# Rework of the output phase: cosine product, combined-row add and mean steps moved between ScalarE, GpSimd DMA and VectorE

A Trainium2 kernel in raw Bass, reviewed for correctness before it was run.

## The reference

~~~python
import numpy as np
import jax
import jax.numpy as jnp
def _softmax(x, axis=-1):
    return jax.nn.softmax(x, axis=axis)
def _gelu(x):
    return jax.nn.gelu(x, approximate=True)
def _silu(x):
    return jax.nn.silu(x)
def _sigmoid(x):
    return jax.nn.sigmoid(x)
def _layernorm(x, axis=-1, eps=1e-05):
    m = jnp.mean(x, axis=axis, keepdims=True)
    v = jnp.var(x, axis=axis, keepdims=True)
    return (x - m) / jnp.sqrt(v + eps)
def _scatter_add(tgt, idx, src, axis=0):
    return tgt.at[idx].add(src)
def _segment_sum(src, seg, n):
    return jax.ops.segment_sum(src, seg, n)
kernel_name = 'mk_gnn_resnorm_d1_gnn_r8_f0331b'
def setup_inputs(seed: int=0):
    np.random.seed(seed)
    _w = jnp.asarray
    def _rec_inputs():
        import jax
        import jax.numpy as jnp
        _gk = jax.random.key(seed)
        x = -0.0002117 + 1 * jax.random.normal(jax.random.fold_in(_gk, 1), (6250, 512), jnp.float32)
        _s = jax.random.randint(jax.random.fold_in(_gk, 2), (50000,), 0, 6250, jnp.int32)
        _d = jax.random.randint(jax.random.fold_in(_gk, 3), (50000,), 0, 6250, jnp.int32)
        _loop = jnp.arange(6250, dtype=jnp.int32)
        src = jnp.concatenate([_s, _d, _loop])
        dst = jnp.concatenate([_d, _s, _loop])
        _o = jnp.argsort(dst, stable=True)
        src = src[_o]
        dst = dst[_o]
        return (x, src, dst)
    x, src, dst = _rec_inputs()
    def _L0_gnn_setup():
        import jax, jax.numpy as jnp
        import numpy as np
        N, D = (6250, 512)
        E = 50000
        P_POW, M_SCALE, EPS = (2, 2, 1e-10)
        def _layer_norm(x, gamma, beta, eps=1e-05):
            mu = jnp.mean(x, axis=-1, keepdims=True)
            var = jnp.mean(jnp.square(x - mu), axis=-1, keepdims=True)
            return (x - mu) * jax.lax.rsqrt(var + eps) * gamma + beta
        def _former(Q, V):
            Q = jax.nn.relu(_layer_norm(Q, 1.0, 0.0))
            H = jnp.sum(Q, axis=1, keepdims=True) ** P_POW
            m = (jnp.max(H) - jnp.min(H)) * M_SCALE
            H = jnp.pi / (2.0 * m) * H
            cosQ = Q * jnp.cos(H)
            sinQ = Q * jnp.sin(H)
            out = cosQ @ (cosQ.T @ V) + sinQ @ (sinQ.T @ V)
            norm = cosQ @ jnp.sum(cosQ, axis=0)[:, None] + sinQ @ jnp.sum(sinQ, axis=0)[:, None] + EPS
            return out / norm
        def _gcn(x, edge_index, Wg, bg):
            loop = jnp.arange(N, dtype=edge_index.dtype)
            src = jnp.concatenate([edge_index[0], loop])
            dst = jnp.concatenate([edge_index[1], loop])
            deg = jax.ops.segment_sum(jnp.ones_like(src, dtype=x.dtype), dst, num_segments=N)
            dinv = jax.lax.rsqrt(jnp.maximum(deg, 1e-12))
            coef = (dinv[src] * dinv[dst])[:, None]
            xw = x @ Wg
            return jax.ops.segment_sum(xw[src] * coef, dst, num_segments=N) + bg
        key = jax.random.key(seed)
        ks = jax.random.split(key, 10)
        s = 1.0 / np.sqrt(D)
        return {'x': jax.random.normal(ks[0], (N, D), dtype=jnp.float32), 'edge_index': jax.random.randint(ks[1], (2, E), 0, N, dtype=jnp.int64), 'Wq': jax.random.uniform(ks[2], (D, D), jnp.float32, -s, s), 'bq': jax.random.uniform(ks[3], (D,), jnp.float32, -s, s), 'Wv': jax.random.uniform(ks[4], (D, D), jnp.float32, -s, s), 'bv': jax.random.uniform(ks[5], (D,), jnp.float32, -s, s), 'Wg': jax.random.uniform(ks[6], (D, D), jnp.float32, -s, s), 'bg': jax.random.uniform(ks[7], (D,), jnp.float32, -s, s), 'gamma': jnp.ones((D,), jnp.float32), 'beta': jnp.zeros((D,), jnp.float32)}
    _L0_gnn_all = _L0_gnn_setup()
    _L0_gnn_in = {k: v for k, v in _L0_gnn_all.items() if k in ('Wq', 'bq', 'Wv', 'bv', 'Wg', 'bg', 'gamma', 'beta')}
    del _L0_gnn_all
    return {'x': x, 'src': src, 'dst': dst, 'L0_gnn_Wq': _L0_gnn_in['Wq'], 'L0_gnn_bq': _L0_gnn_in['bq'], 'L0_gnn_Wv': _L0_gnn_in['Wv'], 'L0_gnn_bv': _L0_gnn_in['bv'], 'L0_gnn_Wg': _L0_gnn_in['Wg'], 'L0_gnn_bg': _L0_gnn_in['bg'], 'L0_gnn_gamma': _L0_gnn_in['gamma'], 'L0_gnn_beta': _L0_gnn_in['beta']}
def reference(x, src, dst, L0_gnn_Wq, L0_gnn_bq, L0_gnn_Wv, L0_gnn_bv, L0_gnn_Wg, L0_gnn_bg, L0_gnn_gamma, L0_gnn_beta):
    import jax
    import jax.numpy as jnp
    def _L0_gnn_ref(x, edge_index, Wq, bq, Wv, bv, Wg, bg, gamma, beta):
        import jax, jax.numpy as jnp
        import numpy as np
        N, D = (6250, 512)
        E = 50000
        P_POW, M_SCALE, EPS = (2, 2, 1e-10)
        def _layer_norm(x, gamma, beta, eps=1e-05):
            mu = jnp.mean(x, axis=-1, keepdims=True)
            var = jnp.mean(jnp.square(x - mu), axis=-1, keepdims=True)
            return (x - mu) * jax.lax.rsqrt(var + eps) * gamma + beta
        def _former(Q, V):
            Q = jax.nn.relu(_layer_norm(Q, 1.0, 0.0))
            H = jnp.sum(Q, axis=1, keepdims=True) ** P_POW
            m = (jnp.max(H) - jnp.min(H)) * M_SCALE
            H = jnp.pi / (2.0 * m) * H
            cosQ = Q * jnp.cos(H)
            sinQ = Q * jnp.sin(H)
            out = cosQ @ (cosQ.T @ V) + sinQ @ (sinQ.T @ V)
            norm = cosQ @ jnp.sum(cosQ, axis=0)[:, None] + sinQ @ jnp.sum(sinQ, axis=0)[:, None] + EPS
            return out / norm
        def _gcn(x, edge_index, Wg, bg):
            loop = jnp.arange(N, dtype=edge_index.dtype)
            src = jnp.concatenate([edge_index[0], loop])
            dst = jnp.concatenate([edge_index[1], loop])
            deg = jax.ops.segment_sum(jnp.ones_like(src, dtype=x.dtype), dst, num_segments=N)
            dinv = jax.lax.rsqrt(jnp.maximum(deg, 1e-12))
            coef = (dinv[src] * dinv[dst])[:, None]
            xw = x @ Wg
            return jax.ops.segment_sum(xw[src] * coef, dst, num_segments=N) + bg
        Q = jax.nn.relu(x @ Wq + bq)
        V = x @ Wv + bv
        out = _former(Q, V) + _gcn(x, edge_index, Wg, bg) + V
        out = _layer_norm(out, gamma, beta)
        out = jax.nn.relu(out)
        return out
    edge_index = jnp.stack([src, dst])
    x = _layernorm(x + _L0_gnn_ref(x, edge_index, L0_gnn_Wq, L0_gnn_bq, L0_gnn_Wv, L0_gnn_bv, L0_gnn_Wg, L0_gnn_bg, L0_gnn_gamma, L0_gnn_beta), axis=-1)
    return x
_drawn_inputs = setup_inputs
def setup_inputs(seed=0):
    import zlib
    import numpy as np
    out = dict(_drawn_inputs(seed))
    spreads = {'L0_gnn_gamma': (1.0, 0.2), 'L0_gnn_beta': (0.0, 0.1)}
    factors = {}
    for name, (base, spread) in spreads.items():
        noise = np.random.default_rng([zlib.crc32(name.encode()), seed]).standard_normal(out[name].shape)
        drawn = base * np.exp(spread * noise) if base else spread * noise
        out[name] = jnp.asarray(drawn.astype(out[name].dtype))
    for name, factor in factors.items():
        out[name] = (out[name] * factor).astype(out[name].dtype)
    return out
~~~

## The kernel before

This version passed the check below.

Parts that the change does not touch are left out, as marked.

~~~python
from contextlib import ExitStack
import numpy as np
import concourse.bass as bass
from concourse import mybir
F32 = mybir.dt.float32
F32R = mybir.dt.float32r
BF16 = mybir.dt.bfloat16
I32 = mybir.dt.int32
U32 = mybir.dt.uint32
U16 = mybir.dt.uint16
ALU = mybir.AluOpType
ACT = mybir.ActivationFunctionType
AX = mybir.AxisListType
P = 128
LEAD = 18
BIG = 4096.0
PI = float(np.pi)
TURN_HI = 6.28125
TURN_MID = float(np.float32(2 * np.pi - 6.28125))
TURN_LO = float(2 * np.pi - 6.28125 - TURN_MID)
ROUND = 12582912.0
HALF_PI = float(np.float32(np.pi / 2))
# ... lines 23 to 26 left out
def build_layer(nc, x, src, dst, Wq, bq, Wv, bv, Wg, bg, gamma, beta, out):
    N, D = x.shape
    E = src.shape[0]
    B = D // P
    TILES = -(-N // P)
    FULL = N // P
    TAIL = N - FULL * P
    CHUNKS = -(-E // P)
    GROUPS = -(-CHUNKS // P)
    HIST = -(-CHUNKS // TILES)
    PER_TILE = 18
    RING = 9
    SPLIT = 3
    AHEAD = 12
    LAY_OUT = 11
    COLS = GROUPS * P
    LN_EPS = 1e-5
    NORM_EPS = 1e-10
    QV_STEPS, COS_STEPS, SIN_STEPS, OUT_STEPS = 3, 6, 6, 3
    QV_LOOPS, COS_LOOPS, SIN_LOOPS = FULL // 3, FULL // 6, FULL // 6
    OUT_LOOPS = FULL // 3
    COS_SEQ = QV_LOOPS + 1
    SIN_SEQ = COS_SEQ + COS_LOOPS
    OUT_SEQ = SIN_SEQ + SIN_LOOPS
    assert B == 4 and TAIL and FULL == 48 and OUT_SEQ + OUT_LOOPS == TILES
    assert HIST * TILES <= COLS and CHUNKS + PER_TILE <= COLS and PER_TILE % RING == 0
    table = nc.dram_tensor("scaled_g", [TILES * P, D], F32).ap()
    values = nc.dram_tensor("values", [TILES * P, D], F32).ap()
    combined = nc.dram_tensor("gcn_plus_values", [TILES * P, D], F32).ap()
    turned_x = nc.dram_tensor("turned_x", [TILES * P, 2 * D], F32).ap()
    ctx = ExitStack()
    with ctx:
        def sb(name, shape, dt):
            return ctx.enter_context(nc.sbuf_tensor(name, shape, dt))
        def sem(name):
            return ctx.enter_context(nc.semaphore(name))
        def bank(name):
            return ctx.enter_context(nc.psum_tensor(name, [P, D], F32))
# ... lines 65 to 126 left out
        HALF = (-(-HIST // 2), HIST // 2)
        mod_hot = [stage[:, 2:6, :].rearrange("p a d -> p (a d)")[:, h * HALF[0] * 64:(h + 1) * HALF[0] * 64]
                   .bitcast(BF16).rearrange("p (c j) -> p c j", j=P) for h in range(2)]
        DIVW = TILES + 1
# ... lines 131 to 143 left out
        def tile_of(ap, t, w=D):
            return ap[:, t * w:(t + 1) * w] if isinstance(t, int) else ap[:, bass.ds(t * w, w)]
        def dram_rows(ap, t, r):
            return ap[t * P:t * P + r, :] if isinstance(t, int) else ap[bass.ds(t * P, r), :]
        def column(ap, c):
            return ap[:, c:c + 1] if isinstance(c, int) else ap[:, bass.ds(c, 1)]
        s = {}
        for name in (
            "setup_done", "pads_set", "dst_loaded", "src_loaded", "bias_loaded", "g_x_turned",
            "g_scaled", "table_written", "own_added", "own_loaded", "combined_stored",
            "combine_loaded", "m_split", "v_kept", "q_biased", "rows_bias_loaded",
            "moment_split", "o_turned", "consts_set", "columns_ready", "chunk_indexed", "extra_indexed",
            "chunk_rounded", "chunk_summed", "extra_landed", "extra_summed", "raw_rounded",
            "g_summed", "g_x_hi", "g_kept", "degrees_kept", "root_taken", "extra_rounded",
            "gcn_combined", "q_summed", "q_rect", "q_stats", "q_root", "q_scaled",
            "q_kept", "angle_ready", "cos_sin_ready", "m_summed", "m_hi", "moment_ready",
            "moment_hi", "sums_kept", "sums_turned", "cs_rounded", "o_products", "o_hi", "o_norm_ready", "o_stats1", "o_squared1", "o_squared2",
            "o_final", "o_scaled2", "dve_chain", "edges_f", "ident_ready", "raw_split",
            "edges_turned", "edges_kept", "limits_ready", "limits_turned", "ranges_ready",
            "ranges_turned", "schedule_ready", "dst_staged", "bins_used", "bins_ready", "g_x_split",
            "degrees_summed", "dinv_ready", "chunk_hot", "chunk_split",
            "extra_split", "gcn_summed", "v_summed", "spread_step", "extremes_turned",
            "factor_spread", "cs_split", "o_split", "o_normed", "o_root1", "o_stats2",
            "o_root2", "variance_linked", "factors_linked", "norm_linked", "mix_linked",
            "affine_linked", "o_factors_linked", "g_raw_loaded", "q_raw_loaded", "v_raw_loaded",
        ):
            s[name] = sem(name)
        landed = [sem(f"row_landed{n}") for n in range(RING)]
        g_x_loaded = [sem(f"g_x_loaded{n}") for n in range(2)]
        x_loaded = [sem(f"x_loaded{n}") for n in range(3)]
        xt_stored = [sem(f"xt_stored{n}") for n in range(4)]
        v_stored = [sem(f"v_stored{n}") for n in range(3)]
        mv_loaded = [sem(f"mv_loaded{n}") for n in range(2)]
        ox_loaded = [sem(f"ox_loaded{n}") for n in range(2)]
        oc_loaded = [sem(f"oc_loaded{n}") for n in range(4)]
        o_stored = [sem(f"o_stored{n}") for n in range(4)]
        block = ctx.enter_context(nc.Block())
        def wait_apart(eng, semaphore, value):
            value = eng.to_reg(value) if not isinstance(value, int) else value
            eng.wait_ge(s["setup_done"], 1)
            eng.wait_ge(semaphore, value)
        def surplus_of(eng, seq):
            return eng.value_load(column(schedule, seq + 2 * TILES), min_val=0, max_val=CHUNKS - 1)
        def surplus_range(eng, seq):
# ... lines 188 to 193 left out
        def after_last(n):
            return isinstance(n, int) and n > FULL
        def in_flight(k, i, steps, span):
            for back in (1, 0):
                for j in range(steps):
# ... lines 199 to 202 left out
        def _(sp):
# ... lines 204 to 214 left out
            def g_load(n, t, r):
                sp.wait_ge(s["g_x_turned"], freed(t, 2))
                sp.dma_start(stage[0:r, n, :], dram_rows(x, t, r)).then_inc(g_x_loaded[n], 16)
            def raw_load(raw, weight, arrived):
                sp.dma_start(raw, weight.rearrange("(k p) n -> p k n", p=P)).then_inc(s[arrived], 16)
# ... lines 220 to 238 left out
            def x_load(t, j):
                sp.wait_ge(s["q_summed"], freed(t, QV_STEPS))
                both = plain(operands[:, 0:6, :]).rearrange("p (l n) d -> p l n d", l=2)[:, :, j, :]
                sp.dma_start(both, xt_view(t)).then_inc(x_loaded[j], 16)
# ... lines 243 to 247 left out
            for t in range(0, TILES):
                sp.wait_ge(s["g_scaled"], t + 1)
                sp.dma_start(dram_rows(table, t, P), tile_of(nodes, t)).then_inc(s["table_written"], 16)
            sp.wait_ge(s["table_written"], 16 * TILES)
            def own_load(seq):
                sp.wait_ge(s["own_added"], freed(seq, 1))
                sp.dma_start(own_rows[:, :], dram_rows(table, seq, P)).then_inc(s["own_loaded"], 16)
            def combine_load(seq):
                sp.wait_ge(s["combined_stored"], seq * 16)
                sp.dma_start(combine[:, :], dram_rows(values, seq, P)).then_inc(s["combine_loaded"], 16)
            def v_is_stored(i):
                sp.wait_ge(v_stored[0], i * 16 + 16)
# ... lines 260 to 275 left out
            def v_load(g, slot, t):
                sp.wait_ge(s["m_split"], freed(g, 2))
                sp.dma_start(stage[:, slot, :], dram_rows(values, t, P)).then_inc(mv_loaded[slot], 16)
            def v_loads(sweep, loops, steps, seq0):
                for i in range(0, loops):
# ... lines 281 to 288 left out
            sp.dma_start(bias[:, 1, :], row(bg)).then_inc(s["rows_bias_loaded"], 16)
            sp.dma_start(bias[:, 0, :], row(gamma)).then_inc(s["rows_bias_loaded"], 16)
            v_load(0, 0, 0)
            v_loads(0, COS_LOOPS, COS_STEPS, COS_SEQ)
            v_load(TILES, 1, 0)
            v_loads(1, SIN_LOOPS, SIN_STEPS, SIN_SEQ)
            sp.wait_ge(s["moment_split"], 8)
            sp.dma_start(bias[:, 1, :], row(beta)).then_inc(s["rows_bias_loaded"], 16)
            def out_loads(n, r):
                sp.wait_ge(o_stored[n % 4], n // 4 * 16)
                sp.wait_ge(s["combined_stored"], n * 16 + 16)
                sp.dma_start(stage[:, 2 + n % 4, :], dram_rows(combined, n, P)).then_inc(oc_loaded[n % 4], 16)
                sp.wait_ge(s["o_stats2"], freed(n, 2))
                sp.dma_start(stage[0:r, n % 2, :], dram_rows(x, n, r)).then_inc(ox_loaded[n % 2], 16)
            def out_round(i):
                own_load(i + OUT_SEQ)
                for j in range(OUT_STEPS):
                    if j == 1:
                        combine_load(i + OUT_SEQ)
                    out_loads(i * OUT_STEPS + j, P)
            for i in range(0, OUT_LOOPS):
                out_round(i)
            out_loads(FULL, TAIL)
            for n in range(4):
                sp.wait_ge(o_stored[n], 16 * len(range(n, TILES, 4)))
        @block.gpsimd
        def _(pool):
# ... lines 316 to 337 left out
            def lay_out(seq):
# ... lines 339 to 341 left out
                if seq >= 2:
                    pool.wait_ge(s["chunk_hot"], done(chunk_number(seq - 2, PER_TILE - 1)))
                pool.tensor_copy(dst_slots[:, at:at + PER_TILE], dst_cols[:, bass.ds(first, PER_TILE)])\
                    .then_inc(s["dst_staged"], 1)
                if seq >= 2:
                    pool.wait_ge(s["chunk_rounded"], done(chunk_number(seq - 2, PER_TILE - 1)))
                pool.tensor_copy(index_slots[:, at:at + PER_TILE], src_cols[:, bass.ds(first, PER_TILE)])\
                    .then_inc(s["chunk_indexed"], 1)
                return surplus
            def gather_tile(seq, surplus):
                at = seq % 2 * PER_TILE
                pool.wait_ge(s["chunk_indexed"], done(seq))
                following = None
                for k in range(PER_TILE):
                    if k == LAY_OUT and seq + 1 < TILES:
                        following = lay_out(seq + 1)
                    if exists(chunk_number(seq, k) - RING):
                        pool.wait_ge(s["chunk_summed"], freed(chunk_number(seq, k), RING))
                    pool.indirect_dma_start(
                        out=plain(row_ring[k % RING]), out_offset=None, in_=table,
                        in_offset=bass.IndirectOffsetOnAxis(ap=index_slots[:, at + k:at + k + 1], axis=0)
                    ).then_inc(landed[k % RING], 16)
                with pool.If(surplus > 0):
                    first, end = surplus_range(pool, seq)
                    with pool.Fori(first + PER_TILE, end) as c:
                        had = pool.snap(extras_done)
                        wait_apart(pool, s["extra_summed"], had + LEAD)
                        pool.tensor_copy(extra_index[:, :], column(src_cols, c))\
                            .then_inc(s["extra_indexed"], 1)
                        wait_apart(pool, s["extra_indexed"], had + (1 + LEAD))
                        pool.indirect_dma_start(
                            out=plain(extra_row[:, :]), out_offset=None, in_=table,
                            in_offset=bass.IndirectOffsetOnAxis(ap=extra_index[:, :], axis=0)
                        ).then_inc(s["extra_landed"], 16)
                        pool.reg_add(extras_done, extras_done, 1)
                return following
            surplus = lay_out(0)
            for seq in range(0, TILES):
                surplus = gather_tile(seq, surplus)
        @block.scalar
        def _(act):
            for name in ("g_x_hi", "g_kept", "chunk_rounded", "q_rect", "q_root",
                         "q_kept", "m_hi", "o_hi", "o_root1", "o_root2", "o_scaled2"):
                act.sem_inc(s[name], LEAD)
            extras_done = act.alloc_register("act_extras")
            act.reg_mov(extras_done, 0)
            def round_weight(n, name, hi):
                act.wait_ge(s[name], 16)
                act.copy(hi, raws[n]).then_inc(s["raw_rounded"], 1)
            round_weight(0, "g_raw_loaded", g_hi)
            def g_step(t, n, r):
                turned = banks[1 + n][:, :].rearrange("p (b c) -> p b c", c=P)[:, :, 0:r]
                x_hi = operands[:, t % 4, :].rearrange("p (b c) -> p b c", c=P)[:, :, 0:r]
                act.wait_ge(s["g_x_turned"], done(t))
                act.wait_ge(s["g_summed"], freed(t, 4))
                act.wait_ge(xt_stored[t % 4], t // 4 * 16)
                act.copy(x_hi, turned).then_inc(s["g_x_hi"], 1)
# ... lines 399 to 421 left out
            def chunk(seq, k):
                n = chunk_number(seq, k)
                act.wait_ge(landed[k % RING], seq * (16 * PER_TILE // RING) + 16 * (k // RING + 1))
                act.wait_ge(s["chunk_summed"], freed(n, SPLIT))
                act.copy(hi_ring[k % SPLIT], plain(row_ring[k % RING])).then_inc(s["chunk_rounded"], 1)
            def extra_chunks(seq, surplus):
                with act.If(surplus > 0):
# ... lines 429 to 435 left out
            def store_combined(seq):
                if exists(seq):
                    act.wait_ge(s["gcn_combined"], done(seq))
                    act.dma_start(dram_rows(combined, seq, P), combine[:, :]).then_inc(s["combined_stored"], 16)
            def v_store(t, j):
                act.wait_ge(s["v_kept"], done(t))
                act.dma_start(dram_rows(values, t, P), stage[:, 3 + j, :]).then_inc(v_stored[j], 16)
            def q_rectify(t):
                q = tile_of(nodes, t)
                act.wait_ge(s["q_biased"], done(t))
                act.activation(q, q, ACT.Relu).then_inc(s["q_rect"], 1)
            def q_root(t, j):
                act.wait_ge(s["q_stats"], done(t))
                act.activation(stats[:, j, 2:3], stats[:, j, 1:2], ACT.Sqrt, bias=ln_eps).then_inc(s["q_root"], 1)
            def q_normalise(t, j):
                q = tile_of(nodes, t)
                act.wait_ge(s["q_scaled"], done(t))
                act.activation(q, q, ACT.Relu, scale=stats[:, j, 3:4], bias=stats[:, j, 4:5],
                               accum_out=column(row_sum, t)).then_inc(s["q_kept"], 1)
            def qv_round(i):
                for k in range(PER_TILE):
# ... lines 457 to 477 left out
            def m_round(sweep, g, slot, before, t):
                f_hi, v_hi = operands[:, 4 * slot, :], operands[:, 4 * slot + 2, :]
                act.wait_ge(s["m_summed"], freed(g, 2))
                act.copy(f_hi, tile_of(nodes, t))
                act.wait_ge(mv_loaded[slot], before * 16 + 16)
                act.activation(v_hi, stage[:, slot, :], ACT.Copy, scale=column(cos_sin, t * 2 + sweep))\
                    .then_inc(s["m_hi"], 1)
            def moments_hi(sweep):
                for b in range(B):
                    act.wait_ge(s["moment_ready"], 4 * sweep + b + 1)
                    act.copy(weights[:, 2 * sweep, b, :], stage[:, 2 + b, :]).then_inc(s["moment_hi"], 1)
            def m_rounds(sweep, loops, steps, seq0, span):
                for i in range(0, loops):
# ... lines 491 to 502 left out
            act.wait_ge(s["cos_sin_ready"], 1)
            act.copy(cs[:, :, 0:2], cos_sin[:, :].rearrange("p (t c) -> p t c", c=2)).then_inc(s["cs_rounded"], 1)
            m_round(0, 0, 0, 0, 0)
            m_rounds(0, COS_LOOPS, COS_STEPS, COS_SEQ, 3)
            m_round(1, TILES, 1, TILES // 2, 0)
            m_rounds(1, SIN_LOOPS, SIN_STEPS, SIN_SEQ, 3)
            def o_round(n, slot):
                act.wait_ge(s["o_turned"], done(n))
                act.wait_ge(s["o_products"], freed(n, 2))
                act.copy(operands[:, 2 * slot, :], turned_banks[slot][:, :]).then_inc(s["o_hi"], 1)
            def o_root(n, j, which):
                st = stats[:, j, :]
                act.wait_ge(s[f"o_stats{which}"], done(n))
                act.activation(operands[:, 5 + n % 2, :], stage[:, 2 + j, :], ACT.Square, bias=st[:, 1:2],
                               accum_out=st[:, 2:3]).then_inc(s[f"o_squared{which}"], 1)
                act.wait_ge(s[f"o_squared{which}"], n + 1)
                act.activation(st[:, 2:3], st[:, 2:3], ACT.Sqrt, bias=ln_eps, scale=1.0 / D)\
                    .then_inc(s[f"o_root{which}"], 1)
            def o_last(n, j, r):
                z = stage[0:r, 2 + j, :]
                act.wait_ge(s["o_final"], done(n))
                act.activation(z, z, ACT.Identity, scale=stats[0:r, j, 3:4], bias=stats[0:r, j, 4:5])\
                    .then_inc(s["o_scaled2"], 1)
                act.wait_ge(s["o_scaled2"], done(n))
                act.dma_start(dram_rows(out, n, r), z).then_inc(o_stored[j], 16)
            def out_round(i):
                for k in range(PER_TILE):
                    if i < OUT_LOOPS and k == AHEAD:
                        surplus = surplus_of(act, i + OUT_SEQ)
                    if i < OUT_LOOPS:
                        chunk(i + OUT_SEQ, k)
                    if k == 3:
                        store_combined(i + (OUT_SEQ - 1))
                    for n, j, at in in_flight(k, i, OUT_STEPS, 6):
                        if at == 3 and not after_last(n + 1):
                            o_round(n + 1, (n + 1) % 2)
                        if at == 10:
                            o_root(n, n % 4, 1)
                        if at == 13:
                            o_root(n, n % 4, 2)
                        if at == 16:
                            o_last(n, n % 4, TAIL if after_last(n + 1) else P)
                if i < OUT_LOOPS:
                    extra_chunks(i + OUT_SEQ, surplus)
            o_round(0, 0)
            out_round(0)
            for i in range(1, OUT_LOOPS):
                out_round(i)
            out_round(OUT_LOOPS)
        @block.vector
        def _(dve):
            def linked(name, item, count):
                step = [0]
                def link(ins, apart=False):
                    step[0] += 1
                    ins.then_inc(s[name], 1)
                    if apart:
                        wait_apart(dve, s[name], item * count + step[0])
                    else:
                        dve.wait_ge(s[name], item * count + step[0])
                return link
            link = linked("dve_chain", 0, 0)
# ... lines 565 to 599 left out
            def between_tiles(t):
# ... lines 601 to 621 left out
                if t == 10:
                    dve.tensor_reduce(lim_hi, grid, AX.X, ALU.max).then_inc(s["limits_ready"], 1)
                if t == 12:
                    dve.wait_ge(s["limits_turned"], 1)
# ... lines 626 to 768 left out
            for n, op in enumerate((ALU.max, ALU.min)):
                link(dve.tensor_reduce(small[:, n:n + 1], h[:, 0:FULL], AX.X, op))
                link(dve.tensor_tensor(small[0:TAIL, n:n + 1], small[0:TAIL, n:n + 1], h[0:TAIL, FULL:TILES], op))
            dve.tensor_scalar(small[:, 1:2], small[:, 1:2], -1.0, None, ALU.mult).then_inc(s["spread_step"], 1)
            dve.wait_ge(s["extremes_turned"], 1)
            link(dve.tensor_reduce(small[0:1, 2:3], banks[3][0:1, 0:P], AX.X, ALU.max))
# ... lines 775 to 777 left out
            link(dve.reciprocal(small[0:1, 5:6], small[0:1, 4:5]))
            dve.tensor_scalar(small[0:1, 6:7], small[0:1, 5:6], PI, None, ALU.mult).then_inc(s["spread_step"], 1)
            dve.wait_ge(s["factor_spread"], 1)
            link(dve.tensor_copy(small[:, 7:8], banks[2][:, 0:1]))
# ... lines 782 to 789 left out
            link(dve.scalar_tensor_tensor(turns, h, -1.0, h, ALU.mult, ALU.max))
            dve.tensor_scalar(pair[:, :, 0], turns, -1.0, HALF_PI, ALU.mult, ALU.add).then_inc(s["angle_ready"], 1)
            dve.wait_ge(s["cs_rounded"], 1)
            dve.tensor_tensor(both_parts[:, :], ident[0:4, 0:2], ident[0:4, 2:4], ALU.add)
            dve.tensor_tensor(cs[:, :, 2:4], pair, plain(cs[:, :, 0:2]), ALU.subtract).then_inc(s["cs_split"], 1)
            def m_split(sweep, g, slot, t):
                f_hi, f_lo = operands[:, 4 * slot, :], operands[:, 4 * slot + 1, :]
                v_hi, v_lo = operands[:, 4 * slot + 2, :], operands[:, 4 * slot + 3, :]
                dve.wait_ge(s["m_hi"], done(g))
                dve.tensor_tensor(f_lo, tile_of(nodes, t), plain(f_hi), ALU.subtract)
                dve.scalar_tensor_tensor(v_lo, stage[:, slot, :], column(cos_sin, t * 2 + sweep),
                                         plain(v_hi), ALU.mult, ALU.subtract).then_inc(s["m_split"], 1)
            def moments(sweep):
                dve.wait_ge(s["m_summed"], done(sweep * TILES + FULL))
                dve.wait_ge(s["rows_bias_loaded"], 32)
                if sweep == 0:
                    dve.tensor_copy(sum_rows, banks[7][0:4, :]).then_inc(s["sums_kept"], 1)
                    dve.wait_ge(s["sums_turned"], 1)
                    link(dve.tensor_copy(moment_sums[:, :], banks[2][:, 0:8]))
                    split_sums = moment_sums[:, :].rearrange("p (b c) -> p b c", c=2)
# ... lines 810 to 814 left out
                for b in range(B):
                    at = 2 * b + sweep
                    dve.scalar_tensor_tensor(stage[:, 2 + b, :], bias[:, 1, :], moment_sums[:, at:at + 1],
                                             banks[3 + b][:, :], ALU.mult, ALU.add).then_inc(s["moment_ready"], 1)
                for b in range(B):
                    dve.wait_ge(s["moment_hi"], 4 * sweep + b + 1)
                    dve.tensor_tensor(weights[:, 2 * sweep + 1, b, :], stage[:, 2 + b, :],
                                      plain(weights[:, 2 * sweep, b, :]), ALU.subtract)\
# ... lines 823 to 839 left out
            def o_split(n, slot):
                dve.wait_ge(s["o_hi"], done(n))
                dve.tensor_tensor(operands[:, 2 * slot + 1, :], turned_banks[slot][:, :],
                                  plain(operands[:, 2 * slot, :]), ALU.subtract).then_inc(s["o_split"], 1)
            def o_norm(n, slot):
                st = stats[:, 4 + slot, :]
                pair = cos_sin[:, 2 * n:2 * n + 2]
                link = linked("norm_linked", n, 2)
                dve.wait_ge(s["o_normed"], done(n))
                link(dve.tensor_tensor_reduce(st[:, 0:4].rearrange("p (l c) -> p l c", c=2),
                                              turned_banks[slot][:, 0:4].rearrange("p (l c) -> p l c", c=2),
                                              pair.unsqueeze(1).to_broadcast([P, 2, 2]), 1.0, NORM_EPS,
                                              ALU.mult, ALU.add, st[:, 6:7]))
                link(dve.reciprocal(st[:, 7:8], st[:, 6:7]))
                dve.tensor_scalar(st[:, 4:6], pair, st[:, 7:8], None, ALU.mult).then_inc(s["o_norm_ready"], 1)
            def less_mean(link, j, total):
                link(total)
                return dve.tensor_scalar(stats[:, j, 1:2], stats[:, j, 0:1], -1.0 / D, None, ALU.mult)
            def o_mix(n, j):
                z, slot = stage[:, 2 + j, :], n % 2
                link = linked("mix_linked", n, 2)
                dve.wait_ge(s["o_products"], done(n))
                dve.wait_ge(s["o_norm_ready"], done(n))
                dve.wait_ge(oc_loaded[j], n // 4 * 16 + 16)
                link(dve.scalar_tensor_tensor(z, banks[3 + 2 * slot][:, :], stats[:, 4 + slot, 4:5], z,
                                              ALU.mult, ALU.add))
                total = dve.scalar_tensor_tensor(z, banks[4 + 2 * slot][:, :], stats[:, 4 + slot, 5:6], z,
                                                 ALU.mult, ALU.add, accum_out=stats[:, j, 0:1])
                less_mean(link, j, total).then_inc(s["o_stats1"], 1)
            def o_affine(n, j):
                z, st = stage[:, 2 + j, :], stats[:, j, :]
                link = linked("affine_linked", n, 4)
                dve.wait_ge(s["o_root1"], done(n))
                link(dve.reciprocal(st[:, 3:4], st[:, 2:3]))
                link(dve.scalar_tensor_tensor(z, z, st[:, 1:2], bias[:, 0, :], ALU.add, ALU.mult))
                link(dve.scalar_tensor_tensor(z, z, st[:, 3:4], bias[:, 1, :], ALU.mult, ALU.add))
                dve.wait_ge(ox_loaded[n % 2], n // 2 * 16 + 16)
                total = dve.scalar_tensor_tensor(z, z, 0.0, stage[:, n % 2, :], ALU.max, ALU.add,
                                                 accum_out=st[:, 0:1])
                less_mean(link, j, total).then_inc(s["o_stats2"], 1)
            def o_factors(n, j):
                st = stats[:, j, :]
                link = linked("o_factors_linked", n, 1)
                dve.wait_ge(s["o_root2"], done(n))
                link(dve.reciprocal(st[:, 3:4], st[:, 2:3]))
                dve.tensor_tensor(st[:, 4:5], st[:, 1:2], st[:, 3:4], ALU.mult)\
                    .then_inc(s["o_final"], 1)
            def out_round(i):
                summing = i < OUT_LOOPS
                if not summing:
                    combine_tile(i + (OUT_SEQ - 1))
                for k in range(PER_TILE):
                    if summing and k == AHEAD:
                        surplus = surplus_of(dve, i + OUT_SEQ)
                    if summing:
                        chunk_step(i + OUT_SEQ, k)
                    for n, j, at in in_flight(k, i, OUT_STEPS, 6):
                        if at == 3 and not after_last(n + 1):
                            o_split(n + 1, (n + 1) % 2)
                        if at == 3:
                            o_norm(n, n % 2)
                        if at == 8:
                            o_mix(n, n % 4)
                        if at == 11:
                            o_affine(n, n % 4)
                        if at == 14:
                            o_factors(n, n % 4)
                if summing:
                    extra_chunks(i + OUT_SEQ, surplus)
            dve.wait_ge(s["rows_bias_loaded"], 48)
            o_split(0, 0)
            out_round(0)
            for i in range(1, OUT_LOOPS):
                out_round(i)
            out_round(OUT_LOOPS)
        @block.tensor
        def _(pe):
            for name in ("g_x_turned", "g_summed", "bins_used", "chunk_summed", "gcn_summed",
                         "v_summed", "q_summed", "m_summed", "o_turned", "o_normed", "o_products"):
                pe.sem_inc(s[name], LEAD)
            pe.sem_inc(s["extra_summed"], LEAD)
            extras_done = pe.alloc_register("pe_extras")
            pe.reg_mov(extras_done, 0)
            def products(out_ap, pairs, start, stop):
                for n, ((a_hi, a_lo), (b_hi, b_lo)) in enumerate(pairs):
                    pe.matmul(out_ap, a_hi, b_hi, start=start and n == 0, stop=False, skip_group_check=True)
                    pe.matmul(out_ap, a_hi, b_lo, start=False, stop=False, skip_group_check=True)
                    last = pe.matmul(out_ap, a_lo, b_hi, start=False, stop=stop and n == len(pairs) - 1,
# ... lines 928 to 955 left out
            def g_turn(t, i, n, r):
                pe.wait_ge(g_x_loaded[n], i * 16 + 16)
                pe.wait_ge(s["g_x_split"], freed(t, 2))
                turn(banks[1 + n], stage[:, n, :], r).then_inc(s["g_x_turned"], 1)
            def bins(t, half):
                pe.wait_ge(s["bins_ready"], done(t * 2 + half))
# ... lines 962 to 969 left out
            def g_tile(t, n, r):
                pe.wait_ge(s["g_x_split"], done(t))
                if t + 2 < TILES:
                    g_turn(t + 2, (t + 2) // 2, n, TAIL if t + 2 == FULL else P)
                pe.wait_ge(s["g_kept"], freed(t, 2))
                g_product(t, n, r, [0, 1])
                bins(t, 0)
# ... lines 977 to 989 left out
            def chunk(seq, k):
                slot = k % SPLIT
                if k == 0:
                    pe.wait_ge(s["gcn_combined"], freed(seq, 2))
                pe.wait_ge(s["chunk_split"], done(chunk_number(seq, k)))
                pe.matmul(gcn_banks[seq % 2][:, :], one_hot[:, slot, :], hi_ring[slot], start=k == 0, stop=False,
# ... lines 996 to 1068 left out
            def m_rounds(sweep, loops, steps, seq0, span):
# ... lines 1070 to 1073 left out
                for i in range(0, loops):
                    for k in range(PER_TILE):
                        for j in range(steps):
# ... lines 1077 to 1079 left out
                            if 0 <= at < span:
                                blocks = [at] if span == 4 else ([0, 1], [2], [3])[at]
                                last = m_products(sweep, (j + sweep) % 2, i * steps + j, P, blocks)
                                if at == span - 1:
                                    last.then_inc(s["m_summed"], 1)
                        if k == AHEAD:
                            surplus = surplus_of(pe, i + seq0)
                        chunk(i + seq0, k)
                    end_tile(i + seq0, surplus)
                pe.wait_ge(s["m_split"], done(FULL + sweep * TILES))
                m_products(sweep, sweep, FULL, TAIL, range(B)).then_inc(s["m_summed"], 1)
            pe.wait_ge(s["v_kept"], done(FULL))
            pe.wait_ge(s["q_biased"], done(FULL))
# ... lines 1093 to 1095 left out
            m_rounds(0, COS_LOOPS, COS_STEPS, COS_SEQ, 3)
            pe.wait_ge(s["sums_kept"], 1)
            for b in range(B):
                last = pe.matmul(banks[2][:, 2 * b:2 * b + 2], sum_rows[:, b * P:(b + 1) * P], both_parts[:, :],
                                 start=True, stop=True)
            last.then_inc(s["sums_turned"], 1)
            pe.wait_ge(s["moment_ready"], 4)
            m_rounds(1, SIN_LOOPS, SIN_STEPS, SIN_SEQ, 3)
            def o_turn(n, slot):
                pe.wait_ge(s["o_split"], freed(n, 2))
                pe.wait_ge(s["o_norm_ready"], freed(n, 2))
                turn(turned_banks[slot], tile_of(nodes, n), P).then_inc(s["o_turned"], 1)
            def o_pairs(slot, blocks):
                hi, lo = operands[:, 2 * slot, :], operands[:, 2 * slot + 1, :]
                return [(hi[:, b * P:(b + 1) * P], lo[:, b * P:(b + 1) * P]) for b in blocks]
            def o_norms(n, slot):
                pe.wait_ge(s["o_split"], done(n))
                both = turned_banks[slot]
                for b, (hi, lo) in enumerate(o_pairs(slot, range(B))):
                    pe.matmul(both[:, 0:4], hi, sums[:, b, :], start=b == 0, stop=False, skip_group_check=True)
                    last = pe.matmul(both[:, 0:2], lo, sums[:, b, 0:2], start=False, stop=b == B - 1,
                                     skip_group_check=True)
                last.then_inc(s["o_normed"], 1)
            def o_product(which, slot, blocks):
                pairs = [(f, (weights[:, 2 * which, b, :], weights[:, 2 * which + 1, b, :]))
                         for b, f in zip(blocks, o_pairs(slot, blocks))]
                return products(banks[3 + 2 * slot + which][:, :], pairs, blocks[0] == 0, blocks[-1] == B - 1)
            def out_round(i, steps):
                for k in range(PER_TILE if steps > 1 else 6):
                    for j in range(steps):
                        n, at, slot = i * OUT_STEPS + j, k - 6 * j, (i * OUT_STEPS + j) % 2
                        if at == 0:
                            if steps > 1:
                                o_turn(n + 1, (n + 1) % 2)
                            pe.wait_ge(s["o_split"], done(n))
                            pe.wait_ge(s["o_stats1"], freed(n, 2))
                            o_norms(n, slot)
                            o_product(0, slot, [0, 1])
                        if at in (1, 2):
                            o_product(0, slot, [at + 1])
                        if at == 3:
                            o_product(1, slot, [0, 1])
                        if at == 4:
                            o_product(1, slot, [2])
                        if at == 5:
                            o_product(1, slot, [3]).then_inc(s["o_products"], 1)
                    if steps > 1 and k == AHEAD:
                        surplus = surplus_of(pe, i + OUT_SEQ)
                    if steps > 1:
                        chunk(i + OUT_SEQ, k)
                if steps > 1:
# ... lines 1147 to 1152 left out
_INS = ["x", "src", "dst", "L0_gnn_Wq", "L0_gnn_bq", "L0_gnn_Wv", "L0_gnn_bv", "L0_gnn_Wg", "L0_gnn_bg",
        "L0_gnn_gamma", "L0_gnn_beta"]
def kernel(**inputs):
# ... lines 1156 to 1159 left out
    for name in _INS:
        a = np.ascontiguousarray(inputs[name])
        arrays[f"in_{name}"] = a
        args.append(nc.dram_tensor(f"in_{name}", a.shape, mybir.dt.from_np(a.dtype), kind="ExternalInput").ap())
    out = nc.dram_tensor("out", inputs["x"].shape, F32, kind="ExternalOutput").ap()
# ... lines 1165 to 1168 left out
~~~

## The change

The change takes work off VectorE in the final output phase. ScalarE now scales the cosine product out of PSUM into the stage row, and an accumulating DMA from the GpSimd queue adds the stored GCN-plus-values rows onto it. VectorE keeps one fused pass that adds the sine product and sums the row. The negative means also move to ScalarE, and the pipeline positions shift by a few steps to make room for the longer chain.

~~~diff
--- before.py
+++ after.py
@@ -156,16 +156,16 @@
             "chunk_rounded", "chunk_summed", "extra_landed", "extra_summed", "raw_rounded",
             "g_summed", "g_x_hi", "g_kept", "degrees_kept", "root_taken", "extra_rounded",
             "gcn_combined", "q_summed", "q_rect", "q_stats", "q_root", "q_scaled",
             "q_kept", "angle_ready", "cos_sin_ready", "m_summed", "m_hi", "moment_ready",
-            "moment_hi", "sums_kept", "sums_turned", "cs_rounded", "o_products", "o_hi", "o_norm_ready", "o_stats1", "o_squared1", "o_squared2",
+            "moment_hi", "sums_kept", "sums_turned", "cs_rounded", "o_products", "o_cosine", "o_added1", "o_mean1", "o_mean2", "o_hi", "o_norm_ready", "o_stats1", "o_squared1", "o_squared2",
             "o_final", "o_scaled2", "dve_chain", "edges_f", "ident_ready", "raw_split",
             "edges_turned", "edges_kept", "limits_ready", "limits_turned", "ranges_ready",
             "ranges_turned", "schedule_ready", "dst_staged", "bins_used", "bins_ready", "g_x_split",
             "degrees_summed", "dinv_ready", "chunk_hot", "chunk_split",
             "extra_split", "gcn_summed", "v_summed", "spread_step", "extremes_turned",
             "factor_spread", "cs_split", "o_split", "o_normed", "o_root1", "o_stats2",
-            "o_root2", "variance_linked", "factors_linked", "norm_linked", "mix_linked",
+            "o_root2", "variance_linked", "factors_linked", "norm_linked",
             "affine_linked", "o_factors_linked", "g_raw_loaded", "q_raw_loaded", "v_raw_loaded",
         ):
             s[name] = sem(name)
         landed = [sem(f"row_landed{n}") for n in range(RING)]
@@ -174,9 +174,9 @@
         xt_stored = [sem(f"xt_stored{n}") for n in range(4)]
         v_stored = [sem(f"v_stored{n}") for n in range(3)]
         mv_loaded = [sem(f"mv_loaded{n}") for n in range(2)]
         ox_loaded = [sem(f"ox_loaded{n}") for n in range(2)]
-        oc_loaded = [sem(f"oc_loaded{n}") for n in range(4)]
+        oc_added = [sem(f"oc_added{n}") for n in range(4)]
         o_stored = [sem(f"o_stored{n}") for n in range(4)]
         block = ctx.enter_context(nc.Block())
         def wait_apart(eng, semaphore, value):
             value = eng.to_reg(value) if not isinstance(value, int) else value
@@ -294,11 +294,8 @@
             v_loads(1, SIN_LOOPS, SIN_STEPS, SIN_SEQ)
             sp.wait_ge(s["moment_split"], 8)
             sp.dma_start(bias[:, 1, :], row(beta)).then_inc(s["rows_bias_loaded"], 16)
             def out_loads(n, r):
-                sp.wait_ge(o_stored[n % 4], n // 4 * 16)
-                sp.wait_ge(s["combined_stored"], n * 16 + 16)
-                sp.dma_start(stage[:, 2 + n % 4, :], dram_rows(combined, n, P)).then_inc(oc_loaded[n % 4], 16)
                 sp.wait_ge(s["o_stats2"], freed(n, 2))
                 sp.dma_start(stage[0:r, n % 2, :], dram_rows(x, n, r)).then_inc(ox_loaded[n % 2], 16)
             def out_round(i):
                 own_load(i + OUT_SEQ)
@@ -347,8 +344,16 @@
                     pool.wait_ge(s["chunk_rounded"], done(chunk_number(seq - 2, PER_TILE - 1)))
                 pool.tensor_copy(index_slots[:, at:at + PER_TILE], src_cols[:, bass.ds(first, PER_TILE)])\
                     .then_inc(s["chunk_indexed"], 1)
                 return surplus
+            def add_combined(step):
+                i, at_step = step // PER_TILE, step % PER_TILE
+                for n, j, at in in_flight(at_step, i, OUT_STEPS, 6) if step >= 0 else ():
+                    if at == 5:
+                        pool.wait_ge(s["o_added1"], done(n))
+                        pool.wait_ge(s["combined_stored"], n * 16 + 16)
+                        pool.dma_start(stage[:, 2 + n % 4, :], dram_rows(combined, n, P), accum_op=ALU.add)\
+                            .then_inc(oc_added[n % 4], 16)
             def gather_tile(seq, surplus):
                 at = seq % 2 * PER_TILE
                 pool.wait_ge(s["chunk_indexed"], done(seq))
                 following = None
@@ -360,8 +365,10 @@
                     pool.indirect_dma_start(
                         out=plain(row_ring[k % RING]), out_offset=None, in_=table,
                         in_offset=bass.IndirectOffsetOnAxis(ap=index_slots[:, at + k:at + k + 1], axis=0)
                     ).then_inc(landed[k % RING], 16)
+                    if seq >= OUT_SEQ:
+                        add_combined((seq - OUT_SEQ) * PER_TILE + k - RING)
                 with pool.If(surplus > 0):
                     first, end = surplus_range(pool, seq)
                     with pool.Fori(first + PER_TILE, end) as c:
                         had = pool.snap(extras_done)
@@ -377,12 +384,14 @@
                 return following
             surplus = lay_out(0)
             for seq in range(0, TILES):
                 surplus = gather_tile(seq, surplus)
+            for step in range(OUT_LOOPS * PER_TILE - RING, (OUT_LOOPS + 1) * PER_TILE):
+                add_combined(step)
         @block.scalar
         def _(act):
             for name in ("g_x_hi", "g_kept", "chunk_rounded", "q_rect", "q_root",
-                         "q_kept", "m_hi", "o_hi", "o_root1", "o_root2", "o_scaled2"):
+                         "q_kept", "m_hi", "o_hi", "o_root1", "o_root2", "o_scaled2", "o_added1", "o_mean1", "o_mean2"):
                 act.sem_inc(s[name], LEAD)
             extras_done = act.alloc_register("act_extras")
             act.reg_mov(extras_done, 0)
             def round_weight(n, name, hi):
@@ -509,11 +518,19 @@
             def o_round(n, slot):
                 act.wait_ge(s["o_turned"], done(n))
                 act.wait_ge(s["o_products"], freed(n, 2))
                 act.copy(operands[:, 2 * slot, :], turned_banks[slot][:, :]).then_inc(s["o_hi"], 1)
+            def o_scale(n):
+                act.wait_ge(s["o_cosine"], done(n))
+                act.wait_ge(s["o_norm_ready"], done(n))
+                act.wait_ge(o_stored[n % 4], n // 4 * 16)
+                act.activation(stage[:, 2 + n % 4, :], banks[3 + 2 * (n % 2)][:, :], ACT.Copy,
+                               scale=stats[:, 4 + n % 2, 4:5]).then_inc(s["o_added1"], 1)
             def o_root(n, j, which):
                 st = stats[:, j, :]
                 act.wait_ge(s[f"o_stats{which}"], done(n))
+                act.activation(st[:, 1:2], st[:, 0:1], ACT.Copy, scale=-1.0 / D).then_inc(s[f"o_mean{which}"], 1)
+                act.wait_ge(s[f"o_mean{which}"], done(n))
                 act.activation(operands[:, 5 + n % 2, :], stage[:, 2 + j, :], ACT.Square, bias=st[:, 1:2],
                                accum_out=st[:, 2:3]).then_inc(s[f"o_squared{which}"], 1)
                 act.wait_ge(s[f"o_squared{which}"], n + 1)
                 act.activation(st[:, 2:3], st[:, 2:3], ACT.Sqrt, bias=ln_eps, scale=1.0 / D)\
@@ -535,13 +552,15 @@
                         store_combined(i + (OUT_SEQ - 1))
                     for n, j, at in in_flight(k, i, OUT_STEPS, 6):
                         if at == 3 and not after_last(n + 1):
                             o_round(n + 1, (n + 1) % 2)
-                        if at == 10:
+                        if at == 4:
+                            o_scale(n)
+                        if at == 12:
                             o_root(n, n % 4, 1)
-                        if at == 13:
+                        if at == 15:
                             o_root(n, n % 4, 2)
-                        if at == 16:
+                        if at == 17:
                             o_last(n, n % 4, TAIL if after_last(n + 1) else P)
                 if i < OUT_LOOPS:
                     extra_chunks(i + OUT_SEQ, surplus)
             o_round(0, 0)
@@ -851,33 +870,24 @@
                                               pair.unsqueeze(1).to_broadcast([P, 2, 2]), 1.0, NORM_EPS,
                                               ALU.mult, ALU.add, st[:, 6:7]))
                 link(dve.reciprocal(st[:, 7:8], st[:, 6:7]))
                 dve.tensor_scalar(st[:, 4:6], pair, st[:, 7:8], None, ALU.mult).then_inc(s["o_norm_ready"], 1)
-            def less_mean(link, j, total):
-                link(total)
-                return dve.tensor_scalar(stats[:, j, 1:2], stats[:, j, 0:1], -1.0 / D, None, ALU.mult)
             def o_mix(n, j):
                 z, slot = stage[:, 2 + j, :], n % 2
-                link = linked("mix_linked", n, 2)
                 dve.wait_ge(s["o_products"], done(n))
-                dve.wait_ge(s["o_norm_ready"], done(n))
-                dve.wait_ge(oc_loaded[j], n // 4 * 16 + 16)
-                link(dve.scalar_tensor_tensor(z, banks[3 + 2 * slot][:, :], stats[:, 4 + slot, 4:5], z,
-                                              ALU.mult, ALU.add))
-                total = dve.scalar_tensor_tensor(z, banks[4 + 2 * slot][:, :], stats[:, 4 + slot, 5:6], z,
-                                                 ALU.mult, ALU.add, accum_out=stats[:, j, 0:1])
-                less_mean(link, j, total).then_inc(s["o_stats1"], 1)
+                dve.wait_ge(oc_added[j], n // 4 * 16 + 16)
+                dve.scalar_tensor_tensor(z, banks[4 + 2 * slot][:, :], stats[:, 4 + slot, 5:6], z,
+                                         ALU.mult, ALU.add, accum_out=stats[:, j, 0:1]).then_inc(s["o_stats1"], 1)
             def o_affine(n, j):
                 z, st = stage[:, 2 + j, :], stats[:, j, :]
-                link = linked("affine_linked", n, 4)
+                link = linked("affine_linked", n, 3)
                 dve.wait_ge(s["o_root1"], done(n))
                 link(dve.reciprocal(st[:, 3:4], st[:, 2:3]))
                 link(dve.scalar_tensor_tensor(z, z, st[:, 1:2], bias[:, 0, :], ALU.add, ALU.mult))
                 link(dve.scalar_tensor_tensor(z, z, st[:, 3:4], bias[:, 1, :], ALU.mult, ALU.add))
                 dve.wait_ge(ox_loaded[n % 2], n // 2 * 16 + 16)
-                total = dve.scalar_tensor_tensor(z, z, 0.0, stage[:, n % 2, :], ALU.max, ALU.add,
-                                                 accum_out=st[:, 0:1])
-                less_mean(link, j, total).then_inc(s["o_stats2"], 1)
+                dve.scalar_tensor_tensor(z, z, 0.0, stage[:, n % 2, :], ALU.max, ALU.add,
+                                         accum_out=st[:, 0:1]).then_inc(s["o_stats2"], 1)
             def o_factors(n, j):
                 st = stats[:, j, :]
                 link = linked("o_factors_linked", n, 1)
                 dve.wait_ge(s["o_root2"], done(n))
@@ -897,13 +907,13 @@
                         if at == 3 and not after_last(n + 1):
                             o_split(n + 1, (n + 1) % 2)
                         if at == 3:
                             o_norm(n, n % 2)
-                        if at == 8:
+                        if at == 10:
                             o_mix(n, n % 4)
-                        if at == 11:
+                        if at == 13:
                             o_affine(n, n % 4)
-                        if at == 14:
+                        if at == 16:
                             o_factors(n, n % 4)
                 if summing:
                     extra_chunks(i + OUT_SEQ, surplus)
             dve.wait_ge(s["rows_bias_loaded"], 48)
@@ -914,9 +924,9 @@
             out_round(OUT_LOOPS)
         @block.tensor
         def _(pe):
             for name in ("g_x_turned", "g_summed", "bins_used", "chunk_summed", "gcn_summed",
-                         "v_summed", "q_summed", "m_summed", "o_turned", "o_normed", "o_products"):
+                         "v_summed", "q_summed", "m_summed", "o_turned", "o_normed", "o_cosine", "o_products"):
                 pe.sem_inc(s[name], LEAD)
             pe.sem_inc(s["extra_summed"], LEAD)
             extras_done = pe.alloc_register("pe_extras")
             pe.reg_mov(extras_done, 0)
@@ -1127,14 +1137,17 @@
                         if at == 0:
                             if steps > 1:
                                 o_turn(n + 1, (n + 1) % 2)
                             pe.wait_ge(s["o_split"], done(n))
-                            pe.wait_ge(s["o_stats1"], freed(n, 2))
+                            pe.wait_ge(s["o_added1"], freed(n, 2))
                             o_norms(n, slot)
                             o_product(0, slot, [0, 1])
                         if at in (1, 2):
-                            o_product(0, slot, [at + 1])
+                            cosine = o_product(0, slot, [at + 1])
+                            if at == 2:
+                                cosine.then_inc(s["o_cosine"], 1)
                         if at == 3:
+                            pe.wait_ge(s["o_stats1"], freed(n, 2))
                             o_product(1, slot, [0, 1])
                         if at == 4:
                             o_product(1, slot, [2])
                         if at == 5:
~~~

## The check

The check is the build for the chip, then a run in the instruction-level simulator with its race detector on. The run must end, and the outputs must be finite and agree with the reference within bounds. The ways it can end:

A. it passes
B. a data race: two accesses to the same memory (SBUF, PSUM or DRAM) that nothing orders, a PSUM bank conflict among them
C. a semaphore race: a wait that different increments can meet, or an increment or clear that is not ordered with a wait and can change what the wait sees
D. deadlock or hang: instructions wait on each other for ever, whether the build finds the cycle, the simulator stops, or the run times out
E. NaN or inf turns up in an output or on the way
F. wrong values: finite, but they differ from the reference by more than the check allows
G. a read of memory that was never written or still holds another tile's data, or an access out of bounds
H. the build refuses the kernel: no space, an operand or instruction that the hardware rules do not allow, or a check of the builder such as low-precision accumulation
I. the chip stops the program with an error

## The review, before the run

`done`, `freed`, most of `in_flight` and the VectorE lead list are not shown. They are read as `t+1+LEAD`, `t-n+1+LEAD`, an enumeration of every live tile position, and an unchanged list.

**Stage row `stage[:, 2 + n % 4, :]`.**
- `o_scale` writes it after `act.wait_ge(o_stored[n % 4], n // 4 * 16)`, so the store of tile n-4 has landed.
- That store is issued at step 6n-7 and the wait stands at 6n+4, both on ScalarE in that order.
- The DMA follows `pool.wait_ge(s["o_added1"], done(n))`. VectorE reads after `oc_added[j]` reaches `n // 4 * 16 + 16`.
- Only one DMA per `oc_added` semaphore can be in flight.
- For n < 4 the row held moments. `o_norm_ready` comes from VectorE after it finished reading them.

**Accumulating DMA.** It is fp32 to fp32 with no cast, issued from GpSimd. The Trainium skill page "DMA: Bandwidth & Descriptors" ties accumulation to that queue. Each destination element is named once. The `combined` rows are guarded by `combined_stored >= n*16+16`.

**PSUM.**
- `banks[3+2*slot]` is written by TensorE and read by ScalarE. `o_cosine` is raised on the last matmul (block 3, `stop` set), and reuse waits for `o_added1` of n-2.
- `banks[4+2*slot]` is still freed by `o_stats1` of n-2, now tested at `at == 3` just before its first write.
- `turned_banks` keeps its `o_split` and `o_norm_ready` waits in `o_turn`.

**Stats.**
- ScalarE reads `stats[:, 4+slot, 4:5]`. `o_norm(n+2)` overwrites it only after `o_normed(n+2)`, which follows TensorE's wait on `o_added1(n)`.
- `o_mix` lost its own `o_norm_ready` wait. The chain `o_norm_ready` → `o_scale` → DMA → `oc_added` still covers column 5.
- Column 1 is now written by ScalarE. Its next reader there waits on `o_mean`, and VectorE waits on `o_root1` or `o_root2`.
- VectorE's rewrite of column 0 in `o_affine` follows `o_root1`, so ScalarE has already read it.

**Counts.**
- `affine_linked` has three links and count 3.
- `o_cosine`, `o_added1`, `o_mean1` and `o_mean2` all receive LEAD.
- Pool steps run from -9 to 278 inside `gather_tile`, then 279 to 305. Position 5 falls at k = 5, 11 and 17, so all 49 tiles get one add, including n = 48 at step 293.
- Semaphores grow by three to about 133, below 256.

**Order of steps.** Tile n starts at step 6n.
- Cosine finishes at 6n+2, norm at 6n+3, scale at 6n+4.
- Pool's add follows gather 6n+14, which needs chunk 6n+5 summed.
- Mix is at 6n+10, root1 at 6n+12, affine at 6n+13, root2 at 6n+15, factors at 6n+16, last at 6n+17.
- Among these stages of one tile, each wait points to an earlier stage. Tile 48 ends at k = 17 of the closing round, which still exists.
- Tile 48 needs `combined` 48, stored at k = 3 of that round, before its scale at k = 4.
- SP's x loads wait on `o_stats2(n-2)` at 6n+1 and are needed at 6n+13.

**Least trusted place: Pool's surplus loop against the delayed add.**
- At the end of round i Pool has issued adds only through k = 8.
- VectorE at k = 16 waits for the add of tile 3i+1, which Pool issues after gather k = 2 of the next round.
- One surplus chunk is harmless, because its `extra_summed` wait concerns earlier rounds only.
- A second surplus chunk in the same tile would wait for the first to be summed, while TensorE waits on VectorE and VectorE on Pool. That would be a cycle.
- A second surplus needs 20 chunks spanned. A tile has 128 + about 2048 ± 45 edges, near 2176, which spans about 18 chunks. Twenty need more than about 2305 edges, roughly 2.9 sigma, and an unlucky alignment.
- Over the 16 tiles of this phase that is well under one percent.

**Numerics.** The scale -1/512 is exact, and the sum is only reordered. Rows past TAIL are handled as before. No new unwritten read appears, since ScalarE fills all 128 partitions before the DMA adds.

A 0.89, B 0.03, C 0.01, D 0.03, E 0.005, F 0.015, G 0.005, H 0.01, I 0.005.

Forecast: A.

## The result

The version passed the check. It also gave the right result on a Trainium2 chip.

## An earlier try

An earlier version of this change deadlocked:

~~~text
DeadlockException: Deadlock detected!
simulate(): machine quiescent with 5 timeline(s) still parked — deadlock:
  core 0 I-1012: parked on SemWait { wait: SyncWait { sync_type: semaphore, id: 229, ant_name: Some("o_stored0"), wait_mode: sem_ge_imm, wait_value: Some(208), wait_reg: None }, receive_overhead_ns: 0 }
  core 0 I-38198: parked on SemWait { wait: SyncWait { sync_type: semaphore, id: 97, ant_name: Some("barrier_Pool_Activation_PE_DVE_SP_release"), wait_mode: sem_ge_imm, wait_value: Some(1), wait_reg: None }, receive_overhead_ns: 4 }
  core 0 I-38200: parked on SemWait { wait: SyncWait { sync_type: semaphore, id: 97, ant_name: Some("barrier_Pool_Activation_PE_DVE_SP_release"), wait_mode: sem_ge_imm, wait_value: Some(1), wait_reg: None }, receive_overhead_ns: 12 }
  core 0 I-38202: parked on SemWait { wait: SyncWait { sync_type: semaphore, id: 97, ant_name: Some("barrier_Pool_Activation_PE_DVE_SP_release"), wait_mode: sem_ge_imm, wait_value: Some(1), wait_reg: None }, receive_overhead_ns: 11 }
[cut]
~~~

From that version to this one:

~~~diff
--- before.py
+++ after.py
@@ -553,19 +553,19 @@
                     for n, j, at in in_flight(k, i, OUT_STEPS, 6):
                         if at == 3 and not after_last(n + 1):
                             o_round(n + 1, (n + 1) % 2)
                         if at == 4:
                             o_scale(n)
                         if at == 12:
                             o_root(n, n % 4, 1)
                         if at == 15:
                             o_root(n, n % 4, 2)
-                        if at == 18:
+                        if at == 17:
                             o_last(n, n % 4, TAIL if after_last(n + 1) else P)
                 if i < OUT_LOOPS:
                     extra_chunks(i + OUT_SEQ, surplus)
             o_round(0, 0)
             out_round(0)
             for i in range(1, OUT_LOOPS):
                 out_round(i)
             out_round(OUT_LOOPS)
         @block.vector
~~~

## Which parts matter

Each of these was run through the same check:

- the change without its part at lines 513 to 543 (from `def o_root(n, j, which):`) of the kernel before: deadlocked ("DeadlockException: Deadlock detected! / simulate(): machine quiescent with 16 timeline(s) still parked — deadlock: /   core 0 I-13399: parked on DeviceAcquire { device: Engine { engine: Activation, component: WAIT_STAGE }, role: OTHER, parts: DeviceParts { mask: 65535, mode: 0 } }")

## Why

As in the review, the helpers not fully shown are read as `done(t)` = t+1+LEAD, `freed(t, n)` = t-n+1+LEAD, and `in_flight` as listing the live tiles of this round and the one before. The step counts below rest on that reading.

**The last position of tile 48 (decided by a run).** There are 18 steps per round, and tile 48 is position 0 of the closing `out_round(OUT_LOOPS)`. Its positions therefore run from 0 to 17, and no later round exists.
- Here `if at == 17:` issues `o_last` for it. The only difference in the earlier try was `if at == 18:`.
- For tile 3i+j, position 18 falls in the next round at k = 0, 6 or 12. Every tile up to 47 has that round; tile 48 does not.
- SP ends with `sp.wait_ge(o_stored[n], 16 * len(range(n, TILES, 4)))`. For n = 0 that is tiles 0, 4, ..., 48, so 13 stores and 208.
- The tool message shows `o_stored0` with `wait_value: Some(208)`, and three printed timelines at the closing barrier.
- In code order, ScalarE's last `out_round` came to its end without the 13th store, and SP then stood at its final wait. SP was waiting for an instruction that was in no engine's program.

**The ScalarE part (shown necessary by a run).** The part at 513 to 543 covers the insertion of `o_scale` and its call, the mean in `o_root`, and the moves to 12, 15 and 17. Without it the run deadlocked.
- As read, VectorE reaches `o_mix(0)` at k = 10 of the first output round and waits for `oc_added[0]`.
- Pool reaches the add of tile 0 after gather k = 14 and waits on `o_added1` for 19, where only LEAD = 18 is given.
- TensorE has its own wait for the same value at tile 2, k = 12, but as read it stops before that, at chunk 11, which the stopped ScalarE has not rounded.
- ScalarE, in `o_root` of tile 0 (position 10 without the part), waits for `o_stats1`, which VectorE never raises for that tile. The printed line names the Activation wait stage, which fits.
- The run does not separate the pieces of that part.

**The stage row.** ScalarE writes it after `act.wait_ge(o_stored[n % 4], n // 4 * 16)`. The accumulating DMA follows `pool.wait_ge(s["o_added1"], done(n))`, and VectorE reads after `dve.wait_ge(oc_added[j], n // 4 * 16 + 16)`. Dropping the middle wait would let the DMA add to old bytes (not run).

**PSUM and factors.** `o_cosine` is raised on the last cosine matmul, before `o_scale` reads the bank. `pe.wait_ge(s["o_added1"], freed(n, 2))` frees that bank, and through `o_normed` it also protects the factor in column 4. The sine bank keeps `o_stats1`, moved to `at == 3`, just before its first write.

**Delay of the add.** The add for tile n is issued after gather 6n+14, which needs chunk 6n+5 summed. VectorE first blocks on that add at 6n+10. That leaves about five steps; a longer delay could close a cycle (not run).

**Not settled.** A tile with two surplus chunks in the output phase may still hang.
- Pool's surplus loop of round i stands before the add of tile 3i+1, which comes after gather k = 2 of the next round.
- VectorE's `o_mix` of that tile is at k = 16 of round i, and TensorE's surplus work comes after its own chunk steps.
- The second surplus trip would wait for TensorE, TensorE for VectorE, and VectorE for Pool.
- No run shown says how many surplus chunks the inputs had, and no run shown was made to force this case.

## On a chip

This version also gave the right result on a Trainium2 chip, as the result states, so for the inputs of that run the values were right there too. Another edge distribution, such as two surplus chunks in one tile gathered during the output phase, is left open by both runs; this rests on the code alone.

## The review in hindsight

The forecast was right. The deciding step was "Tile 48 ends at k = 17 of the closing round, which still exists." The earlier try shows that this was the boundary that mattered: one position later, the last store is never issued. The review checked the longest pipeline against the last tile rather than a middle one.

The count of Pool's adds, "including n = 48 at step 293", made the same end-of-loop check for the new DMA.

The review also found the surplus-loop cycle and kept its forecast by estimating how rarely a tile spans 20 chunks. The pass does not contradict that, but nothing shown says that it tests the case.

One loose end is "Semaphores grow by three to about 133, below 256." The count of the kernel's own names is right, but the deadlock message gives `o_stored0` the id 229, so the headroom seems smaller than that count suggests. It did not affect the result.

## What to carry to other kernels

When a stage of a software pipeline moves to a later step, compute the last position that the last tile can reach in the closing round, and check that every stage up to its final store still falls inside. A stage one step past the end raises no error where it is written: it is silently never issued, and here it showed as a final wait that lacked the increment of one store. When a result is handed to another engine, check that the producer of each new semaphore is really issued for every tile, because waiters on several engines can stop together if it is not.
